# A change to a kernel

A Trainium2 kernel in raw Bass. Each change is traced through the code before it is run; then its result is given, and at the end why.

## The inputs

From the reference program:

~~~python
kernel_name = 'mk_vit_tower_d1_tok_img768_r4_a71a41'
~~~

The reference program's inputs, by name, type and shape:

~~~text
x: float32 [32, 3, 96, 96]
L0_tok_W: float32 [192, 768]
L0_tok_b: float32 [192]
L0_attn_ln1_w: float32 [192]
L0_attn_ln1_b: float32 [192]
L0_attn_ln2_w: float32 [192]
L0_attn_ln2_b: float32 [192]
L0_attn_decay: float32 [192]
L0_attn_first: float32 [192]
L0_attn_Wk_a: float32 [192, 192]
L0_attn_Wv_a: float32 [192, 192]
L0_attn_Wr_a: float32 [192, 192]
L0_attn_Wo_a: float32 [192, 192]
L0_attn_Wk_f: float32 [768, 192]
L0_attn_Wv_f: float32 [192, 768]
L0_attn_Wr_f: float32 [192, 192]
L0_ffn_norm1_w: float32 [192]
L0_ffn_norm1_b: float32 [192]
L0_ffn_qkv_w: float32 [576, 192]
L0_ffn_qkv_b: float32 [576]
L0_ffn_proj_w: float32 [192, 192]
L0_ffn_proj_b: float32 [192]
L0_ffn_norm2_w: float32 [192]
L0_ffn_norm2_b: float32 [192]
L0_ffn_w_gate: float32 [192, 8]
L0_ffn_W1: float32 [8, 192, 768]
L0_ffn_b1: float32 [8, 768]
L0_ffn_W2: float32 [8, 768, 192]
L0_ffn_b2: float32 [8, 192]
~~~

## The kernel

This version passes the check below. Parts that the changes do not touch are left out, as marked.

~~~python
from contextlib import ExitStack
import concourse.bass as bass
from concourse import mybir
F32 = mybir.dt.float32
I32 = mybir.dt.int32
U32 = mybir.dt.uint32
ALU = mybir.AluOpType
ACT = mybir.ActivationFunctionType
AX = mybir.AxisListType
B, NT, C = 32, 36, 192
TOK = B * NT
PD = 768
KP = PD // 128
G = 4
GI = B // G
GT = GI * NT
T = 96
GTILES = GT // T
TILES = TOK // T
C1 = C - 128
HID = 768
HB = HID // 128
NH, HD = 12, 16
HS = 3
NS = NH // HS
HW = HD + 1
SW = HS * HW
E = 8
MT = (2 * TOK + E * 127) // 128
FULL = 2 * TOK // 128
EPS = 1e-5
FAR = -1e38
WHOLE = 1.5 * 2.0 ** 30
CI = 16
IC = CI + CI // 2
PITCH = NT + 1
WL = IC * PITCH + 1
WS = WL + 1
WN = IC * NT
CONST = [("ident", 128), ("iota", 128), ("before", T), ("ones", T), ("head0", 8), ("head1", 4),
         ("slab", C), ("slot", MT + 1), ("token", TILES), ("spare", 1), ("keep", E * TILES),
         ("tile", TILES), ("power", 6)]
CHAN = ["ln1_w", "ln1_b", "ln2_w", "ln2_b", "n1_w", "n1_b", "n2_w", "n2_b", "decay", "first",
        "q_b", "k_b", "v_b"]
def offsets(parts):
    at, out = 0, {}
    for name, n in parts:
        out[name] = (at, n)
        at += n
    return out, at
CAT, CN = offsets(CONST)
VAT = {name: 2 * i for i, name in enumerate(CHAN)}
ORDER = """
# ... lines 54 to 70 left out
def schedule():
    return [tuple(int(x) if x.isdigit() and not (i == 1 and s[:5] in ("stats", "apply") or s[:4] == "turn" and i == 1) else x
                  for i, x in enumerate(s.split(":"))) for s in ORDER.split()]
WKV_PARTS = 7
WARM = 4
ON_ACT = ""
def kvr_blocks(w):
    return range(1) if w == 1 else range(2)
def kf_blocks(half):
    return range(HB // 2 * half, HB // 2 * (half + 1))
# ... lines 81 to 96 left out
        return [("vt", t) for t in tiles]
    if kind in ("s", "pt", "pv", "ot"):
        return [(kind, x)]
    if kind == "proj":
        return [("proj", t) for t in tiles]
    if kind == "logits":
        return [("lg", x)]
    return []
def moe_jobs():
    out = [("rank",), ("gturn",)] + [("b2", t) for t in range(0, TILES, 2)] + [("list",)]
    out += [("xt", 0), ("xt", 1), ("h", 0, 0), ("h", 0, 1)]
    for j in range(MT):
        if j + 1 < MT:
            out += [("h", j + 1, 0), ("h", j + 1, 1)]
        if j + 2 < MT:
            out.append(("xt", j + 2))
        out.append(("y", j))
    return out
def build(nc, xp, chan, const, tokw, tokb, kvrw, wow, kfw, rfw, vfw, qkvw, projw, projb, gatew,
          w1a, w1b, w2, b2, out):
    STEPS = schedule()
    JOBS = [j for s in STEPS for j in jobs_of(s)] + moe_jobs()
    NBANK = 8
    PLACE = {j: (n % NBANK, n // NBANK) for n, j in enumerate(JOBS)}
    LNS = [s[1:] for s in STEPS if s[0] == "stats"]
    APPLIED = [s[1:] for s in STEPS if s[0] == "apply"]
    BY_ACT = [s for s in APPLIED if f"{s[0]}{s[1]}" in ON_ACT.split()]
    BY_DVE = [s for s in APPLIED if s not in BY_ACT]
    TURNED = [s[1:] for s in STEPS if s[0] == "turn"]
    assert LNS and len(set(JOBS)) == len(JOBS)
    ctx = ExitStack()
    with ctx:
        def sb(name, shape, dt=F32):
            return ctx.enter_context(nc.sbuf_tensor(name, shape, dt))
        def sem(name):
            return ctx.enter_context(nc.semaphore(name))
        ARENA = 2 * E * HID + E * HB * C
        arena = sb("arena", [128, ARENA])
        at = [0]
        def carve(n):
            at[0] += n
            assert at[0] <= ARENA
            return arena[:, at[0] - n:at[0]]
        K, KU, V, ER = ([carve(WS) for _ in range(2)] for _ in range(4))
        W, MF, MB, E1F, E1B, E2F, E2B, EVF, EVB = (carve(WS) for _ in range(9))
        P3 = carve(3 * WN)
        Z = [carve(WN) for _ in range(2)]
        TOKW = carve(KP * C)
        WOWODD = carve(C)
        W1A = arena[:, 0:E * HID].rearrange("p (e n) -> p e n", e=E)
        W1B = arena[:, E * HID:2 * E * HID].rearrange("p (e n) -> p e n", e=E)
        W2 = arena[:, 2 * E * HID:ARENA].rearrange("p (e n) -> p e n", e=E)
        patch = sb("patch", [128, G * KP * GT])
        XP = patch[:, :].rearrange("p (n k t) -> p n k t", n=TILES, k=KP)
        KE = [patch[:, i * GI * NH * NT:(i + 1) * GI * NH * NT] for i in range(2)]
        ffn = sb("ffn", [128, HB * GT + GTILES * C + 2 * HID])
        KF = ffn[:, 0:HB * GT].rearrange("p (m t) -> p m t", m=HB)
        TH = ffn[:, HB * GT:HB * GT + GTILES * C].rearrange("p (t c) -> p t c", t=GTILES)
        KFW = ffn[:, HB * GT + GTILES * C:].rearrange("p (b n) -> p b n", b=2)
        KVRW = sb("kvrw", [128, 2, 3 * C])
        WOW = sb("wow", [128, 2, C])
        rvw = sb("rvw", [128, 2 * HID])
        RFW = rvw[:, 0:2 * C].rearrange("p (b n) -> p b n", b=2)
        VFW = rvw[:, 2 * C:2 * C + HB * C].rearrange("p (m n) -> p m n", m=HB)
        QKVW = sb("qkvw", [128, 2, 3 * C])
        PROJW = sb("projw", [128, 2, C])
        HTB = KVRW[:, :, :].rearrange("p b n -> p (b n)").rearrange("p (r b t) -> p r b t", r=2, b=2)
        GATEW = sb("gatew", [128, 2, E])
        CH = sb("chans", [128, 2 * len(CHAN)])
        WU = sb("wu", [128, 4])
        KB = sb("kb", [128, NH])
        CO = sb("consts", [128, CN])
        TOKB = sb("tokb_s", [T, C])
        B2 = sb("b2_s", [T, C])
        H = sb("h", [T, TILES, C])
        X = sb("x", [T, TILES, C])
        XH = sb("xh", [T, 2 * GTILES, C])
        HT = sb("ht", [128, 2, 2, GT])
        ST = sb("st", [T, TILES, 6])
        MV = sb("mv", [T, TILES, 2])
        VA = sb("va", [T, G, 2, GTILES])
        RS = sb("rs", [T, G, 2, GTILES])
        NB = {k: sb("nb_" + k, [T, G, 2, GTILES]) for k in "a2bg"}
        SHIFT = sb("shift", [T, TILES])
        QT = sb("qt", [128, 2, 2, GT + 32])
        KT = sb("kt", [128, 2, GT])
        VT = sb("vt", [T, GTILES, NH, HW])
        vs_ = sb("vs", [128, GI * NS * SW])
        VS = vs_[0:HS * NT, :].rearrange("p (i c) -> p i c", i=GI)
        S = sb("s", [128, 2, NH * NT])
        MX = sb("mx", [128, 2, NH])
        RI = sb("ri", [128, 2, NH])
        PT = sb("pt", [108, 2, 512])
        O = sb("o", [128, 2, C])
        OT = sb("ot", [128, 2, 2, GT])
        LG = sb("lg", [T, TILES, E])
        TOP = sb("top", [T, TILES, E])
        TIX = sb("tix", [T, TILES, E], U32)
        banks = ctx.enter_context(nc.psum_tensor("banks", [128, NBANK, 512], F32))
        names = ["chan", "const", "tokw", "tokb", "kvrw", "wow", "kfw", "rfw", "vfw", "qkvw", "projw",
                 "gatew", "b2", "w1a", "w1b", "w2"]
        loaded = {n: sem("loaded_" + n) for n in names}
        patch_loaded = [sem(f"patch_loaded{t}") for t in range(TILES)]
        bank_full = [sem(f"bank_full{b}") for b in range(NBANK)]
        bank_free = [sem(f"bank_free{b}") for b in range(NBANK)]
        cleared = sem("cleared")
        weights_cleared = sem("weights_cleared")
        dve_step = sem("dve_step")
        act_step = sem("act_step")
        pool_step = sem("pool_step")
# ... lines 207 to 225 left out
        xh_stored = [sem(f"xh_stored{g}") for g in range(G)]
# ... lines 227 to 242 left out
        we_ready = sem("we_ready")
        def full(eng, job):
            b, n = PLACE[job]
            eng.wait_ge(bank_full[b], n + 1)
            return banks[:, b, :]
        def freed(ins, job):
            ins.then_inc(bank_free[PLACE[job][0]], 1)
        def taken(eng, job):
            b, n = PLACE[job]
            eng.wait_ge(bank_free[b], n + 1)
        def const_(name, rows=128):
            a, n = CAT[name]
            return CO[0:rows, a:a + n]
        def chan_(name, b, lo=0, hi=None):
            a = VAT[name] + b
            return CH[lo:(128 if b == 0 else C1) if hi is None else hi, a:a + 1]
        def turned_(eng, kind, g):
            for b in range(2):
                taken(eng, ("turn", kind, g, b))
        def normalised(eng, step):
            if step in BY_ACT:
                eng.wait_ge(xh_scaled, BY_ACT.index(step) + 1)
            else:
                eng.wait_ge(xh_ready, BY_DVE.index(step) + 1)
        def xh_free(eng, kind, g):
            k = APPLIED.index((kind, g))
            earlier = [i for i in range(k) if APPLIED[i][1] % 2 == g % 2]
            if earlier:
                kk, gg = APPLIED[earlier[-1]]
                full(eng, ("turn", kk, gg, 1))
                if kk == "g":
                    eng.wait_ge(xh_stored[gg], 16)
        class Chain:
            def __init__(self, eng, s):
                self.eng, self.s, self.n = eng, s, 0
            def then(self, ins):
                self.n += 1
                ins.then_inc(self.s, 1)
            def settle(self):
                self.eng.wait_ge(self.s, self.n)
            def step(self, ins):
                self.then(ins)
                self.settle()
        def used(eng):
            return eng.value_load(USED[0:1, 0:1], min_val=FULL, max_val=MT)
        def pair(a):
            return range(a, min(a + 2, MT))
        def bc(ap, shape):
            return ap.to_broadcast(shape)
        def here(x):
            return x[:, 1:1 + IC * PITCH].rearrange("p (i t) -> p i t", t=PITCH)[:, :, 0:NT]
        def before(x):
            return x[:, 0:IC * PITCH].rearrange("p (i t) -> p i t", t=PITCH)[:, :, 0:NT]
        def behind(x):
            return x[:, 2:2 + IC * PITCH].rearrange("p (i t) -> p i t", t=PITCH)[:, :, 0:NT]
        def dense(x):
            return x.rearrange("p (i t) -> p i t", t=NT)
        def group_tiles(g):
            return range(GTILES * g, GTILES * (g + 1))
        rat = [0]
        def rcarve(n):
            rat[0] += n
            assert rat[0] <= G * KP * GT
            return patch[0:T, rat[0] - n:rat[0]]
        NC2 = 2 * TILES
        NACT = 8
        ONEB = rcarve(NC2 * 128).rearrange("p (i b) -> p i b", b=128)
        RT = rcarve(NC2 * 2 * MT).rearrange("p (i a) -> p i a", a=2 * MT)
        AA = rcarve(NC2 * MT).rearrange("p (i a) -> p i a", a=MT)
        GM = rcarve(TILES * T).rearrange("p (t k) -> p t k", t=TILES)
        qat = {"q": 0, "k": 0}
        def qcarve(n, where="q"):
            whole = QT[:, :, :, :].rearrange("p a b t -> p (a b t)") if where == "q" else KT[:, :, :].rearrange("p b t -> p (b t)")
            qat[where] += n
            assert qat[where] <= whole.shape[1]
            return whole[:, qat[where] - n:qat[where]]
        MK, TMP = (qcarve(2 * TILES * E)[0:T].rearrange("p (c e t) -> p c e t", c=2, e=E) for _ in range(2))
        M12, CUM, EXC, GF, GF2, SF = (qcarve(TILES * E)[0:T] for _ in range(6))
        GFT = qcarve(T)[0:T]
        IXF, DD, TE, END, BASE, SL, AQ, BB = (qcarve(NC2)[0:T] for _ in range(8))
        TG = qcarve(2 * NC2, "k")[0:T].rearrange("p (i c) -> p i c", c=2)
        EJC = qcarve(MT * E, "k")[0:T].rearrange("p (j e) -> p j e", e=E)
        EJ = qcarve(MT, "k")[0:T]
        assert MT <= 32 and 128 * 9 >= TOK
        fat = [0]
        def fcarve(n):
            fat[0] += n
            assert fat[0] <= ffn.shape[1]
            return ffn[:, fat[0] - n:fat[0]]
        XG = [vs_[:, C * i:C * (i + 1)] for i in range(3)]
        YG = [S[:, i, 0:C] for i in range(2)]
        XT = [fcarve(256).rearrange("p (b t) -> p b t", b=2) for _ in range(2)]
        LST = fcarve(2 * MT)
        LT2 = fcarve(2 * MT).rearrange("p (a j) -> p a j", a=2)
        IG, IS, EJI = (fcarve(MT).bitcast(I32) for _ in range(3))
        USED = fcarve(1).bitcast(I32)
        HST = [fcarve(HID) for _ in range(2)]
        WE = [x.rearrange("p (b n) -> p b n", b=2) for x in (rvw[:, :], fcarve(2 * HID))]
        v_dram = nc.dram_tensor("v_scratch", [TOK, NH * HW], F32).ap()
        xh_dram = nc.dram_tensor("xh_scratch", [TOK, C], F32).ap()
        block = ctx.enter_context(nc.Block())
        @block.sync
        def _(sp):
            def load(name, dst, src):
                sp.dma_start(dst, src).then_inc(loaded[name], 16)
            load("tokw", TOKW, tokw)
            for t in range(TILES):
                sp.dma_start(XP[:, t], xp[t]).then_inc(patch_loaded[t], 16)
                if t == 0:
                    load("tokb", TOKB[:, :], tokb)
                    load("chan", CH[:, :], chan)
                if t == 1:
                    load("const", CO[:, :], const)
                if t == 4:
                    for b in range(2):
                        thirds = kvrw[:, b, :].rearrange("p (w c) -> p w c", w=3)
                        load("kvrw", KVRW[:, b, 0:3 * 128].rearrange("p (w c) -> p w c", w=3), thirds[:, :, 0:128])
                        load("kvrw", KVRW[:, b, 3 * 128:].rearrange("p (w c) -> p w c", w=3), thirds[:, :, 128:C])
            load("wow", WOW[:, 0, :], wow[:, 0, :])
            load("wow", WOW[0:C1, 1, :], wow[0:C1, 1, :])
            load("wow", WOWODD[C1:128, :], wow[C1:128, 1, :])
            load("kfw", KFW, kfw)
            load("rfw", RFW, rfw)
            load("vfw", VFW, vfw)
            for b in range(2):
                rows = 128 if b == 0 else C1
                thirds = qkvw[0:rows, b, :].rearrange("p (w c) -> p w c", w=3)
                load("qkvw", QKVW[0:rows, b, 0:256].rearrange("p (w c) -> p w c", w=2), thirds[:, 0:2, 0:128])
                load("qkvw", QKVW[0:rows, b, 256:384].rearrange("p (w c) -> p w c", w=2), thirds[:, 0:2, 128:C])
                load("qkvw", QKVW[0:rows, b, 384:], thirds[:, 2, :])
            load("projw", PROJW[:, 0, :], projw[:, 0, :])
            load("projw", PROJW[0:C1, 1, :], projw[0:C1, 1, :])
            load("projw", PROJW[C1:C1 + 1, 1, :], projb[0:1, :])
            load("projw", PROJW[C1 + 1:128, 1, :], projw[C1 + 1:128, 1, :])
            load("gatew", GATEW[:, :, :], gatew)
            load("b2", B2[:, :], b2)
            wo_seen = n_experts = 0
            def experts(upto):
                nonlocal n_experts
                for e in range(n_experts, upto):
                    load("w1a", W1A[:, e, :], w1a[:, e, :])
                    load("w1b", W1B[0:C1 + 1, e, :], w1b[:, e, :])
                    load("w2", W2[:, e, :], w2[:, e, :])
                n_experts = upto
            for step in STEPS:
                kind, g = step[0], step[-1]
                if kind == "apply" and step[1] == "g":
                    normalised(sp, step[1:])
                    sp.dma_start(xh_dram[GT * g:GT * (g + 1), :].rearrange("(t p) c -> p t c", p=T),
                                 XH[:, GTILES * (g % 2):GTILES * (g % 2 + 1), :]).then_inc(xh_stored[g], 16)
                if kind == "vt":
                    sp.wait_ge(ones_set, 1)
                    for t in group_tiles(g):
                        taken(sp, ("vt", t))
                    sp.dma_start(v_dram[GT * g:GT * (g + 1), :].rearrange("(t p) c -> p t c", p=T),
                                 VT[:, :, :, :].rearrange("p t h x -> p t (h x)")).then_inc(v_stored[g], 16)
                if kind == "vl":
                    half = step[1]
                    sp.wait_ge(v_stored[g], 16)
                    if g:
                        full(sp, ("pv", GI // 2 * (g - 1) + 2 * half + 1))
                    images = slice(4 * half, 4 * half + 4)
                    src = v_dram[GT * g:GT * (g + 1), :].rearrange("(i t) c -> t i c", t=NT)[:, images, :]
                    for h in range(HS):
                        sp.dma_start(VS[NT * h:NT * (h + 1), images, :], src).then_inc(v_loaded[2 * g + half], 16)
                if kind == "wo":
                    wo_seen += 1
                if kind == "pt" and wo_seen == G:
                    if n_experts == 0:
                        full(sp, ("wo", TILES - 1))
                        full(sp, ("wo", TILES - GTILES - 1))
                    full(sp, step)
                    experts((g + 1) * E // (G * GI // 2))
            sp.wait_ge(index_ready, 1)
            for t in range(0, TILES, 2):
                taken(sp, ("b2", t))
            sp.dma_start(out[0:TOK, :].rearrange("(t p) c -> p t c", p=T), H[:, :, :]).then_inc(base_stored, 16)
            sp.dma_start(out[TOK:TOK + 128, :], O[:, 0, :]).then_inc(base_stored, 16)
            sp.wait_ge(base_stored, 32)
            sp.wait_ge(all_added, 1)
        @block.gpsimd
        def _(pool):
# ... lines 425 to 432 left out
            pool.sem_inc(cleared, 1)
            ch.then(pool.memset(HT[C1:128, :, 1, :], 0.0))
            ch.then(pool.memset(QKVW[C1:128, 1, :], 0.0))
            ch.then(pool.memset(WOW[C1:128, 1, :], 0.0))
            ch.then(pool.memset(OT[C1:128, :, 1, :], 0.0))
            ch.then(pool.memset(QT[C1:128, :, 1, 0:GT], 0.0))
            ch.settle()
            ch.step(pool.memset(WOWODD[0:C1, :], 0.0))
            pool.sem_inc(weights_cleared, 1)
            ch.step(pool.memset(OT[C1:C1 + 1, :, 1, :], 1.0))
            pool.memset(VT[:, :, :, HD:HW], 1.0).then_inc(ones_set, 1)
            nstat = 0
            for step in STEPS:
                kind, g = step[0], step[-1]
                if kind == "stats":
                    n = 2 if step[1] in "ab" else 1
                    pool.wait_ge(var_ready, nstat + 1)
                    src = VA[:, g, 0:n, :].rearrange("p a t -> p (a t)")
                    dst = RS[:, g, 0:n, :].rearrange("p a t -> p (a t)")
                    pool.tensor_tensor(dst, src, const_("power", T)[:, 0:n * GTILES], ALU.pow).then_inc(rstd_ready, 1)
                    nstat += 1
            pool.wait_ge(list_ready, 1)
            for g in range(G):
                pool.wait_ge(xh_stored[g], 16)
            def gather(j):
                if j >= 3:
                    full(pool, ("xt", j - 3))
                pool.indirect_dma_start(XG[j % 3], None, xh_dram[:, :],
                                        bass.IndirectOffsetOnAxis(ap=IG[:, j:j + 1], axis=0)).then_inc(gathered[j % 3], 16)
            def scatter(j):
                taken(pool, ("y", j))
                if j == 0:
                    pool.wait_ge(index_ready, 1)
                    pool.wait_ge(base_stored, 32)
                else:
                    pool.wait_ge(scattered, 16 * j)
                pool.indirect_dma_start(out[:, :], bass.IndirectOffsetOnAxis(ap=IS[:, j:j + 1], axis=0),
                                        YG[j % 2], None, compute_op=ALU.add).then_inc(scattered, 16)
            for j in range(3):
# ... lines 472 to 477 left out
            def gathers(a):
                if a < MT:
                    with pool.If(n_used > a):
                        for j in (a + 1, a + 2):
                            if j < MT:
                                gather(j)
            def done(n):
                pool.wait_ge(scattered, 16 * n)
                pool.sem_inc(all_added, 1)
            def rest(a):
                if a >= MT:
                    return done(MT)
                with pool.If(n_used > a):
                    gathers(a + 2)
                    for j in pair(a):
                        scatter(j)
                    rest(a + 2)
                with pool.Else():
                    done(a)
# ... lines 497 to 501 left out
        def _(act):
            ch = Chain(act, act_step)
            A = act.activation
            act.wait_ge(loaded["chan"], 16)
            act.wait_ge(cleared, 1)
            affine = {"a": ("ln1_w", "ln1_b"), "2": ("ln2_w", "ln2_b"), "b": ("n1_w", "n1_b"), "g": ("n2_w", "n2_b")}
            for step in STEPS:
# ... lines 509 to 544 left out
                            def dst(x):
                                return here(x)[lo:hi, cols, :]
# ... lines 547 to 557 left out
                if kind == "wexp":
                    for what in EXPS[step[2]:step[2] + 1]:
# ... lines 560 to 566 left out
                        else:
                            x = here(E1F if what == "e1f" else E1B)
                            ch.step(A(x[:, 0:CI, :], x[:, 0:CI, :], ACT.Exp, bias=WU[:, 0:1]))
                            A(x[:, CI:IC, :], x[:, CI:IC, :], ACT.Exp, bias=WU[:, 1:2]).then_inc(exp_ready, 1)
                if kind == "kf":
                    if ffs(STEPS, g):
# ... lines 573 to 581 left out
                if kind == "rv":
                    t = step[1]
                    gg, i = divmod(t, GTILES)
                    if ffs(STEPS, gg):
                        act.wait_ge(h_ready, ffs(STEPS, gg)[1])
                    ps = full(act, ("rv", t))
                    A(TH[0:T, i, :], ps[0:T, 0:C], ACT.Tanh, scale=0.5).then_inc(th_ready, 1)
                if kind == "qk":
                    if g >= 2:
# ... lines 591 to 616 left out
                if kind == "vm":
                    half = step[1]
                    act.wait_ge(v_loaded[2 * g + half], 16 * HS)
                    for h in range(HS):
                        v = VS[:, 4 * half:4 * half + 4, :].rearrange("p i (s x) -> p i s x", s=NS)[:, :, :, HW * h:HW * (h + 1)]
                        A(v, v, ACT.Copy, scale=const_("slab", HS * NT)[:, HD * h:HD * h + 1]).then_inc(v_masked[2 * g + half], 1)
                if kind == "exp":
                    p = step[1]
                    taken(act, ("s", p))
                    A(S[:, p % 2, :], S[:, p % 2, :], ACT.Exp, scale=HD ** -0.5).then_inc(p_ready, 1)
                if kind == "pt":
                    p = step[1]
# ... lines 629 to 633 left out
                if kind == "ot":
# ... lines 635 to 640 left out
                    for b in range(2):
                        rows = 128 if b == 0 else C1
                        src = ps[0:rows, 128 * b:128 * b + 128].rearrange("p (a q) -> p a q", a=2)[:, :, 0:NT]
                        dst = OT[0:rows, gg % 2, b, 2 * NT * q:2 * NT * (q + 1)].rearrange("p (a q) -> p a q", a=2)
                        ins = A(dst, src, ACT.Identity, bias=chan_("v_b", b))
                        if b == 1:
                            freed(ins, job)
            act.wait_ge(top_ready, 1)
            A(DD[:, 0:TILES], DD[:, 0:TILES], ACT.Exp).then_inc(e2_ready, 1)
            ps = full(act, ("gturn",))
            freed(A(GFT[:, :], ps[0:T, 0:T], ACT.Copy), ("gturn",))
            taken(act, ("gturn",))
            for t in range(TILES):
                A(GM[:, t, :], GFT[:, :], ACT.Copy, scale=const_("tile", T)[:, t:t + 1]).then_inc(gm_ready, 1)
            act.wait_ge(bb_ready, 1)
            for i in range(NACT):
                A(ONEB[:, i, :], const_("iota", T), ACT.Abs, bias=BB[:, i:i + 1], scale=-1.0).then_inc(apart_ready, 1)
            for i in range(NACT):
                act.wait_ge(apart_ready, i + 1)
                A(ONEB[:, i, :], ONEB[:, i, :], ACT.Relu, bias=1.0, scale=-1.0).then_inc(table2_ready, 1)
            act.wait_ge(index_ready, 1)
            def turned(j):
                job = ("xt", j)
                ps = full(act, job)
                if j >= 2:
                    full(act, ("h", j - 2, 1))
                A(XT[j % 2][:, 0, :], ps[:, 0:128], ACT.Identity, bias=chan_("n2_b", 0), scale=chan_("n2_w", 0))
                freed(A(XT[j % 2][0:C1, 1, :], ps[0:C1, 128:256], ACT.Identity, bias=chan_("n2_b", 1), scale=chan_("n2_w", 1)), job)
            def gelu(j):
                if j >= 2:
                    full(act, ("y", j - 2))
                for i in range(2):
                    job = ("h", j, i)
                    ps = full(act, job)
                    freed(A(HST[j % 2][:, 384 * i:384 * (i + 1)], ps[:, 0:384], ACT.Gelu), job)
            turned(0)
            turned(1)
            gelu(0)
            for j in range(1, FULL):
                gelu(j)
                if j + 1 < MT:
                    turned(j + 1)
            n_used = used(act)
            def rest(a):
                if a < MT:
                    with act.If(n_used > a):
                        for j in pair(a):
                            gelu(j)
                            if j + 1 < MT:
                                turned(j + 1)
                        rest(a + 2)
            rest(FULL)
        @block.vector
        def _(dve):
            ch = Chain(dve, dve_step)
            TTR, TS, STT, CP, RED = dve.tensor_tensor, dve.tensor_scalar, dve.scalar_tensor_tensor, dve.tensor_copy, dve.tensor_reduce
            dve.memset(O[:, :, :], 0.0).then_inc(warm_ready, 1)
            dve.wait_ge(loaded["chan"], 16)
            dve.wait_ge(cleared, 1)
            ch.step(TS(WU[:, 0:4], CH[:, VAT["decay"]:VAT["decay"] + 4], 1.0 / NT, None, ALU.mult))
# ... lines 701 to 703 left out
            dve.sem_inc(wu_ready, 1)
            dve.wait_ge(loaded["const"], 16)
            for b, heads in ((0, 8), (1, 4)):
                TS(KB[:, 8 * b:8 * b + heads], const_(f"head{b}"), CH[:, VAT["k_b"] + b:VAT["k_b"] + b + 1], None, ALU.mult).then_inc(kb_ready, 1)
            dve.wait_ge(loaded["tokb"], 16)
            def tok(t):
                ps = full(dve, ("tok", t))
                freed(TTR(H[:, t, :], ps[0:T, 0:C], TOKB[:, :], ALU.add), ("tok", t))
# ... lines 712 to 731 left out
            def apply(kind, g):
# ... lines 733 to 735 left out
                mean = MV[:, GTILES * g:GTILES * (g + 1), 0]
                STT(NB[kind][:, g, 0:m, :], RS[:, g, 0:m, :], -1.0, bc(mean.unsqueeze(1), [T, m, GTILES]), ALU.mult, ALU.mult).then_inc(nb_ready, 1)
                if (kind, g) in BY_ACT:
                    return
# ... lines 740 to 746 left out
            def ready(ins):
                ins.then_inc(diff_ready, 1)
            def exped(n):
                dve.wait_ge(exp_ready, n)
# ... lines 751 to 802 left out
            def wo(g):
                for i, t in enumerate(group_tiles(g)):
                    ps = full(dve, ("wo", t))
                    freed(STT(X[:, t, :], H[:, t, :], RS[:, g, 0, i:i + 1], ps[0:T, 0:C], ALU.mult, ALU.add), ("wo", t))
                for t in group_tiles(g):
                    taken(dve, ("wo", t))
            def hx(g):
                sl = slice(GTILES * g, GTILES * (g + 1))
                ch.step(TTR(H[:, sl, :], H[:, sl, :], X[:, sl, :], ALU.add))
            nth = [0]
            def rv(t):
                ps = full(dve, ("rv", t))
                nth[0] += 1
                dve.wait_ge(th_ready, nth[0])
                freed(STT(TH[0:T, t % GTILES, :], TH[0:T, t % GTILES, :], 1.0, ps[0:T, C:2 * C], ALU.add, ALU.mult), ("rv", t))
            def ff(g):
                for i, t in enumerate(group_tiles(g)):
                    taken(dve, ("rv", t))
                    ch.then(STT(H[:, t, :], TH[0:T, i, :], 0.5, H[:, t, :], ALU.mult, ALU.add))
                ch.settle()
                dve.sem_inc(h_ready, 1)
            def score(p):
                ps = full(dve, ("s", p))[:, 0:NH * NT].rearrange("p (h k) -> p h k", h=NH)
                e = S[:, p % 2, :].rearrange("p (h k) -> p h k", h=NH)
                ch.step(RED(MX[:, p % 2, :], ps, AX.X, ALU.max))
                if p >= 2:
                    full(dve, ("pt", p - 2))
                freed(TTR(e, ps, bc(MX[:, p % 2, :].unsqueeze(2), [128, NH, NT]), ALU.subtract), ("s", p))
            def weighted(p):
                ps = full(dve, ("pv", p))[:, 0:NS * SW].rearrange("p (h x) -> p h x", x=HW)
                ch.step(dve.reciprocal(RI[:, p % 2, :], ps[:, :, HD]))
                if p >= 2:
                    full(dve, ("ot", p - 2))
                freed(TTR(O[:, p % 2, :].rearrange("p (h d) -> p h d", h=NH), ps[:, :, 0:HD],
                          bc(RI[:, p % 2, :].unsqueeze(2), [128, NH, HD]), ALU.mult), ("pv", p))
            def proj(g):
                for i, t in enumerate(group_tiles(g)):
                    ps = full(dve, ("proj", t))
                    freed(STT(X[:, t, :], H[:, t, :], RS[:, g, 0, i:i + 1], ps[0:T, 0:C], ALU.mult, ALU.add), ("proj", t))
                for t in group_tiles(g):
                    taken(dve, ("proj", t))
            def base(g):
                ch.step(TTR(SHIFT[:, GTILES * g:GTILES * (g + 1)], NB["a"][:, g, 0, :], NB["b"][:, g, 0, :], ALU.add))
                for t in group_tiles(g):
                    ch.then(STT(H[:, t, :], H[:, t, :], SHIFT[:, t:t + 1], X[:, t, :], ALU.add, ALU.add))
            def logits(g):
                ps = full(dve, ("lg", g))[0:T, 0:GTILES * E].rearrange("p (t e) -> p t e", e=E)
                freed(CP(LG[:, GTILES * g:GTILES * (g + 1), :], ps), ("lg", g))
                taken(dve, ("lg", g))
                for t in group_tiles(g):
                    ch.then(dve.max(TOP[:, t, :], LG[:, t, :]))
                ch.settle()
                for t in group_tiles(g):
                    ch.then(dve.max_index(TIX[:, t, :], TOP[:, t, :], LG[:, t, :]))
                ch.settle()
# ... lines 858 to 885 left out
            def te(x):
                return x.rearrange("p (t e) -> p t e", e=E)
# ... lines 888 to 914 left out
            et = lambda x: x.rearrange("p (e t) -> p e t", e=E)
            freed(TTR(et(SF), et(ps[0:T, 0:T]), bc(BASE[:, 0:E].unsqueeze(2), [T, E, TILES]), ALU.add), ("rank",))
            taken(dve, ("rank",))
            ch.step(TTR(TMP, MK, bc(et(SF).unsqueeze(1), [T, 2, E, TILES]), ALU.mult))
            ch.step(RED(SL.rearrange("p (c t) -> p c t", c=2), TMP.rearrange("p c e t -> p c t e"), AX.X, ALU.add))
            ch.step(TS(AQ, SL, -63.5, WHOLE, ALU.add, ALU.add))
            ch.step(TS(AQ, AQ, WHOLE, None, ALU.subtract))
            ch.step(TTR(BB, SL, AQ, ALU.subtract))
            dve.sem_inc(bb_ready, 1)
            ch.step(TTR(AA, bc(slot[:, 0:MT].unsqueeze(1), [T, NC2, MT]), bc(AQ.unsqueeze(2), [T, NC2, MT]), ALU.is_equal))
            TTR(RT.rearrange("p i (c a) -> p i c a", c=2), bc(AA.unsqueeze(2), [T, NC2, 2, MT]), bc(TG.unsqueeze(3), [T, NC2, 2, MT]),
                ALU.mult).then_inc(rt_ready, 1)
            for i in range(NACT, NC2, 4):
                TTR(ONEB[:, i:i + 4, :], bc(iota.unsqueeze(1), [T, 4, 128]), bc(BB[:, i:i + 4].unsqueeze(2), [T, 4, 128]),
                    ALU.is_equal).then_inc(table_ready, 1)
            ch.step(TTR(EJC[:, :, :], bc(slot[:, 0:MT].unsqueeze(2), [T, MT, E]), bc(END[:, 0:E].unsqueeze(1), [T, MT, E]), ALU.is_ge))
            ch.step(RED(EJ[:, :], EJC[:, :, :], AX.X, ALU.add))
            ch.then(TS(EJI[0:T, :], EJ[:, :], float(E - 1), None, ALU.min))
            ch.step(TS(USED[0:T, :], END[:, E - 1:E], 1.0 / 128, None, ALU.mult))
            ch.then(dve.memset(O[:, 0, :], 0.0))
            for j in range(2):
                ch.then(dve.memset(XT[j][C1:C1 + 1, 1, :], 1.0))
            def weights(j):
                if j >= 2:
                    full(dve, ("h", j - 2, 1))
                e = dve.value_load(EJI[0:1, j:j + 1], min_val=0, max_val=E - 1)
                we = WE[j % 2]
                ch.then(CP(we[:, 0:1, :], W1A[:, bass.ds(e, 1), :]))
                ch.step(CP(we[0:C1 + 1, 1:2, :], W1B[0:C1 + 1, bass.ds(e, 1), :]))
                dve.sem_inc(we_ready, 1)
            full(dve, ("rv", TILES - 1))
            dve.wait_ge(loaded["w1a"], 16 * E)
            dve.wait_ge(loaded["w1b"], 16 * E)
            weights(0)
            ps = full(dve, ("list",))
            TS(IG[:, :], ps[:, 0:MT], -1.0, 0.0, ALU.add, ALU.max).then_inc(list_ready, 1)
            freed(CP(LST[:, :], ps[:, 0:2 * MT]), ("list",))
            taken(dve, ("list",))
            ch.step(TS(LT2[:, 1, :], LST[:, 0:MT], 0.0, const_("spare"), ALU.is_equal, ALU.mult))
            ch.step(STT(IS[:, :], LST[:, 0:MT], -1.0, LT2[:, 1, :], ALU.add, ALU.add))
            dve.sem_inc(index_ready, 1)
            ch.settle()
            for t in range(0, TILES, 2):
                ps = full(dve, ("b2", t))[0:T, 0:2 * C].rearrange("p (t c) -> p t c", t=2)
                freed(TTR(H[:, t:t + 2, :], ps, H[:, t:t + 2, :], ALU.add), ("b2", t))
                if t == 4:
                    weights(1)
            def gated(j):
                if j + 2 < MT:
                    weights(j + 2)
                if j >= 2:
                    dve.wait_ge(scattered, 16 * (j - 1))
                ps = full(dve, ("y", j))
                freed(TS(YG[j % 2], ps[:, 0:C], LST[:, MT + j:MT + j + 1], None, ALU.mult), ("y", j))
            for j in range(FULL):
                gated(j)
            n_used = used(dve)
            def rest(a):
                if a < MT:
                    with dve.If(n_used > a):
                        for j in pair(a):
                            gated(j)
                        rest(a + 2)
            rest(FULL)
        @block.tensor
        def _(pe):
            ident = const_("ident")
            mm = pe.matmul
            def begin(job):
                b, n = PLACE[job]
                if n:
                    pe.wait_ge(bank_free[b], n)
                return banks[:, b, :]
            def end(ins, job):
                ins.then_inc(bank_full[PLACE[job][0]], 1)
            pe.wait_ge(warm_ready, 1)
            for _ in range(WARM):
                mm(banks[:, NBANK - 1, 0:2 * C], O[:, 0, 0:128], O[:, :, :].rearrange("p b c -> p (b c)"), start=True, stop=True)
            pe.wait_ge(loaded["tokw"], 16)
            tw = TOKW.rearrange("p (k c) -> p k c", k=KP)
            def over_channels(dst, moving, stationary):
                mm(dst, stationary[0], moving[0], start=True, stop=False)
                return mm(dst, stationary[1], moving[1], start=False, stop=True)
            def w_(wt, lo, hi):
                return wt[:, 0, lo:hi], wt[:, 1, lo:hi]
            def h_(g, lo, hi, ht=HT):
                return ht[:, g % 2, 0, lo:hi], ht[:, g % 2, 1, lo:hi]
            seen = set()
            def need(*ns):
                for n in ns:
                    if n not in seen:
                        pe.wait_ge(loaded[n], 16 * {"kvrw": 4, "wow": 3, "qkvw": 6, "projw": 4}.get(n, 1))
                        seen.add(n)
            for step in STEPS:
# ... lines 1009 to 1050 left out
                elif kind == "rv":
# ... lines 1052 to 1056 left out
                    if i == 0:
                        pe.wait_ge(kf_ready, HB * (nth + 1))
                    for m in range(HB):
                        ins = mm(ps[0:T, C:2 * C], KF[:, m, T * i:T * (i + 1)], VFW[:, m, :], start=(m == 0), stop=(m == HB - 1))
# ... lines 1061 to 1098 left out
                elif kind == "pv":
# ... lines 1100 to 1102 left out
                    gg, q = divmod(p, GI // 2)
                    pe.wait_ge(v_masked[2 * gg + q // 2], HS)
                    for s in range(NS):
                        for a in range(2):
# ... lines 1107 to 1115 left out
                elif kind == "proj":
# ... lines 1117 to 1119 left out
                    for i, t in enumerate(group_tiles(g)):
                        ps = begin(("proj", t))
                        o0 = OT[:, g % 2, 0, T * i:T * (i + 1)]
                        o1 = OT[:, g % 2, 1, T * i:T * (i + 1)]
                        end(over_channels(ps[0:T, 0:C], w_(PROJW, 0, C), (o0, o1)), ("proj", t))
                elif kind == "logits":
                    need("gatew")
                    turned_(pe, "g", g)
                    ps = begin(("lg", g))
                    for i in range(GTILES):
                        ins = over_channels(ps[0:T, E * i:E * (i + 1)], w_(GATEW, 0, E), h_(g, T * i, T * (i + 1)))
                    end(ins, ("lg", g))
            pe.wait_ge(mask_ready, 1)
            ps = begin(("rank",))
            mm(ps[0:T, 0:TILES * E], const_("before", T), M12[:, :], start=True, stop=False)
            pe.wait_ge(mask_ready, 2)
            mm(ps[0:T, 0:TILES * E], const_("ones", T), EXC[:, :], start=False, stop=True)
            end(mm(ps[0:T, T:T + E], const_("ones", T), CUM.rearrange("p (e t) -> p e t", e=E)[:, :, TILES - 1], start=True, stop=True), ("rank",))
            pe.wait_ge(gf_ready, 1)
            ps = begin(("gturn",))
            end(pe.transpose(ps[0:T, 0:T], GF[:, :], ident[0:T, 0:T]), ("gturn",))
            need("b2")
            for t in range(0, TILES, 2):
                pe.wait_ge(gm_ready, t + 2)
                ps = begin(("b2", t))
                mm(ps[0:T, 0:C], GM[:, t, :], B2[:, :], start=True, stop=True)
                end(mm(ps[0:T, C:2 * C], GM[:, t + 1, :], B2[:, :], start=True, stop=True), ("b2", t))
            ps = begin(("list",))
            pe.wait_ge(rt_ready, 1)
            for i in range(NC2):
                if i < NACT:
                    pe.wait_ge(table2_ready, i + 1)
                elif i % 4 == 0:
                    pe.wait_ge(table_ready, (i - NACT) // 4 + 1)
                ins = mm(ps[:, 0:2 * MT], ONEB[:, i, :], RT[:, i, :], start=(i == 0), stop=(i == NC2 - 1))
            end(ins, ("list",))
            for n in ("w1a", "w1b", "w2"):
                pe.wait_ge(loaded[n], 16 * E)
            def tile_expert(j):
                return pe.value_load(EJI[0:1, j:j + 1], min_val=0, max_val=E - 1)
            def turn_tokens(j):
                pe.wait_ge(gathered[j % 3], 16 * (j // 3 + 1))
                ps = begin(("xt", j))
                pe.transpose(ps[:, 0:128], XG[j % 3][:, 0:128], ident)
                end(pe.transpose(ps[0:C1, 128:256], XG[j % 3][:, 128:C], ident), ("xt", j))
            def up(j):
                taken(pe, ("xt", j))
                if j == 0:
                    pe.wait_ge(index_ready, 1)
                pe.wait_ge(we_ready, j + 1)
                for i in range(2):
                    ps = begin(("h", j, i))
                    for k in range(3):
                        at_ = 384 * i + 128 * k
                        h = ps[:, 128 * k:128 * (k + 1)]
                        mm(h, WE[j % 2][:, 0, at_:at_ + 128], XT[j % 2][:, 0, :], start=True, stop=False)
                        ins = mm(h, WE[j % 2][0:C1 + 1, 1, at_:at_ + 128], XT[j % 2][0:C1 + 1, 1, :], start=False, stop=True)
                    end(ins, ("h", j, i))
                if j < FULL:
                    expert[j] = tile_expert(j)
            def down(j):
                e = expert[j] if j < FULL else tile_expert(j)
                ps = begin(("y", j))
                for k in range(HB):
                    if k % 3 == 0:
                        taken(pe, ("h", j, k // 3))
                    ins = mm(ps[:, 0:C], HST[j % 2][:, 128 * k:128 * (k + 1)], W2[:, bass.ds(e, 1), C * k:C * (k + 1)],
                             start=(k == 0), stop=(k == HB - 1))
                end(ins, ("y", j))
            expert = {}
            turn_tokens(0)
# ... lines 1191 to 1193 left out
            def ahead(j):
                if j + 1 < MT:
                    up(j + 1)
                if j + 2 < MT:
                    turn_tokens(j + 2)
# ... lines 1199 to 1201 left out
            def rest(a):
                if a >= MT:
                    down(MT - 1)
                    return
                with pe.If(n_used > a):
                    ahead(a - 1)
                down(a - 1)
                with pe.If(n_used > a):
                    if a + 1 < MT:
                        ahead(a)
                        down(a)
                    rest(a + 2)
            rest(FULL)
EXPS = ("e1f", "e2f", "e1b", "e2b", "p")
def ffs(steps, g):
    order = [s[-1] for s in steps if s[0] == "ff"]
    n = order.index(g)
    return (order[n - 1], n) if n else None
# ... lines 1220 to 1232 left out
def kernel(**inputs):
# ... lines 1234 to 1237 left out
    def blocks(w):
        return np.stack([w[0:128], np.concatenate([w[128:192], w[128:192]])], 1)
    def rows(v, n):
        return np.broadcast_to(v, (n, len(v)))
    qb = a["L0_ffn_qkv_b"]
# ... lines 1243 to 1257 left out
    arrays = {
# ... lines 1259 to 1266 left out
        "b2": np.tile(a["L0_ffn_b2"], (TILES, 1)),
# ... lines 1268 to 1270 left out
    for name, v in arrays.items():
        data["in_" + name] = np.ascontiguousarray(v)
        args[name] = nc.dram_tensor("in_" + name, v.shape, F32, kind="ExternalInput").ap()
    args["out"] = nc.dram_tensor("out_0", (TOK + 128, C), F32, kind="ExternalOutput").ap()
# ... lines 1275 to 1278 left out
~~~

## The check

Each version is built for the chip and then run in the instruction-level simulator with its race detector on. The run must end, and the outputs must be finite and agree with the reference within bounds. A version can fail by a data race, a semaphore race, a deadlock, NaN or inf, wrong values, a read of memory that it has not written, or a refusal by the build. The simulator fills memory that was never written with NaN and refuses most reads of bytes that still belong to an earlier tile.

## Change 1, to the kernel above

~~~diff
--- before.py
+++ after.py
@@ -103,7 +103,7 @@
         return [("lg", x)]
     return []
 def moe_jobs():
-    out = [("rank",), ("gturn",)] + [("b2", t) for t in range(0, TILES, 2)] + [("list",)]
+    out = [("rank",), ("gturn",)] + [("b2", t) for t in range(0, TILES, 2)] + [("b1",), ("list",)]
     out += [("xt", 0), ("xt", 1), ("h", 0, 0), ("h", 0, 1)]
     for j in range(MT):
         if j + 1 < MT:
@@ -144,7 +144,9 @@
         TOKW = carve(KP * C)
         WOWODD = carve(C)
         W1A = arena[:, 0:E * HID].rearrange("p (e n) -> p e n", e=E)
-        W1B = arena[:, E * HID:2 * E * HID].rearrange("p (e n) -> p e n", e=E)
+        W1B = arena[:, E * HID:E * HID + E * HID // 2].rearrange("p (e n) -> p e n", e=E)
+        B1ROWS = arena[0:E * HB, E * HID + E * HID // 2:E * HID + E * HID // 2 + 128]
+        B1 = arena[:, 2 * E * HID - E * HB:2 * E * HID].rearrange("p (e m) -> p e m", e=E)
         W2 = arena[:, 2 * E * HID:ARENA].rearrange("p (e n) -> p e n", e=E)
         patch = sb("patch", [128, G * KP * GT])
         XP = patch[:, :].rearrange("p (n k t) -> p n k t", n=TILES, k=KP)
@@ -194,7 +196,7 @@
         TIX = sb("tix", [T, TILES, E], U32)
         banks = ctx.enter_context(nc.psum_tensor("banks", [128, NBANK, 512], F32))
         names = ["chan", "const", "tokw", "tokb", "kvrw", "wow", "kfw", "rfw", "vfw", "qkvw", "projw",
-                 "gatew", "b2", "w1a", "w1b", "w2"]
+                 "gatew", "b2", "w1a", "w1b", "b1", "w2"]
         loaded = {n: sem("loaded_" + n) for n in names}
         patch_loaded = [sem(f"patch_loaded{t}") for t in range(TILES)]
         bank_full = [sem(f"bank_full{b}") for b in range(NBANK)]
@@ -271,7 +273,7 @@
                 kk, gg = APPLIED[earlier[-1]]
                 full(eng, ("turn", kk, gg, 1))
                 if kk == "g":
-                    eng.wait_ge(xh_stored[gg], 16)
+                    eng.wait_ge(xh_stored[gg], 32)
         class Chain:
             def __init__(self, eng, s):
                 self.eng, self.s, self.n = eng, s, 0
@@ -329,7 +331,7 @@
             fat[0] += n
             assert fat[0] <= ffn.shape[1]
             return ffn[:, fat[0] - n:fat[0]]
-        XG = [vs_[:, C * i:C * (i + 1)] for i in range(3)]
+        XG = [vs_[:, 256 * i:256 * (i + 1)] for i in range(3)]
         YG = [S[:, i, 0:C] for i in range(2)]
         XT = [fcarve(256).rearrange("p (b t) -> p b t", b=2) for _ in range(2)]
         LST = fcarve(2 * MT)
@@ -337,9 +339,9 @@
         IG, IS, EJI = (fcarve(MT).bitcast(I32) for _ in range(3))
         USED = fcarve(1).bitcast(I32)
         HST = [fcarve(HID) for _ in range(2)]
-        WE = [x.rearrange("p (b n) -> p b n", b=2) for x in (rvw[:, :], fcarve(2 * HID))]
+        WE = [rvw[:, 0:HID + HID // 2 + HB], fcarve(HID + HID // 2 + HB)]
         v_dram = nc.dram_tensor("v_scratch", [TOK, NH * HW], F32).ap()
-        xh_dram = nc.dram_tensor("xh_scratch", [TOK, C], F32).ap()
+        xh_dram = nc.dram_tensor("xh_scratch", [TOK, 256], F32).ap()
         block = ctx.enter_context(nc.Block())
         @block.sync
         def _(sp):
@@ -381,15 +383,20 @@
                 nonlocal n_experts
                 for e in range(n_experts, upto):
                     load("w1a", W1A[:, e, :], w1a[:, e, :])
-                    load("w1b", W1B[0:C1 + 1, e, :], w1b[:, e, :])
+                    for r in range(2):
+                        load("w1b", W1B[C1 * r:C1 * (r + 1), e, :], w1b[0:C1, e, HID // 2 * r:HID // 2 * (r + 1)])
                     load("w2", W2[:, e, :], w2[:, e, :])
+                if n_experts == 0:
+                    load("b1", B1ROWS, w1b[C1, :, :].rearrange("e (m p) -> (e m) p", p=128))
                 n_experts = upto
             for step in STEPS:
                 kind, g = step[0], step[-1]
                 if kind == "apply" and step[1] == "g":
                     normalised(sp, step[1:])
-                    sp.dma_start(xh_dram[GT * g:GT * (g + 1), :].rearrange("(t p) c -> p t c", p=T),
-                                 XH[:, GTILES * (g % 2):GTILES * (g % 2 + 1), :]).then_inc(xh_stored[g], 16)
+                    rows = xh_dram[GT * g:GT * (g + 1), :].rearrange("(t p) c -> p t c", p=T)
+                    xh = XH[:, GTILES * (g % 2):GTILES * (g % 2 + 1), :]
+                    sp.dma_start(rows[:, :, 0:C], xh).then_inc(xh_stored[g], 16)
+                    sp.dma_start(rows[:, :, C:256], xh[:, :, 128:C]).then_inc(xh_stored[g], 16)
                 if kind == "vt":
                     sp.wait_ge(ones_set, 1)
                     for t in group_tiles(g):
@@ -453,7 +460,7 @@
                     nstat += 1
             pool.wait_ge(list_ready, 1)
             for g in range(G):
-                pool.wait_ge(xh_stored[g], 16)
+                pool.wait_ge(xh_stored[g], 32)
             def gather(j):
                 if j >= 3:
                     full(pool, ("xt", j - 3))
@@ -665,14 +672,17 @@
                 if j >= 2:
                     full(act, ("h", j - 2, 1))
                 A(XT[j % 2][:, 0, :], ps[:, 0:128], ACT.Identity, bias=chan_("n2_b", 0), scale=chan_("n2_w", 0))
-                freed(A(XT[j % 2][0:C1, 1, :], ps[0:C1, 128:256], ACT.Identity, bias=chan_("n2_b", 1), scale=chan_("n2_w", 1)), job)
+                freed(A(XT[j % 2][:, 1, :], ps[:, 128:256], ACT.Identity, bias=chan_("n2_b", 1, 0, 128), scale=chan_("n2_w", 1, 0, 128)), job)
             def gelu(j):
                 if j >= 2:
                     full(act, ("y", j - 2))
                 for i in range(2):
                     job = ("h", j, i)
                     ps = full(act, job)
-                    freed(A(HST[j % 2][:, 384 * i:384 * (i + 1)], ps[:, 0:384], ACT.Gelu), job)
+                    for m in range(3 * i, 3 * i + 3):
+                        ins = A(HST[j % 2][:, 128 * m:128 * (m + 1)], ps[:, 128 * (m % 3):128 * (m % 3 + 1)], ACT.Gelu,
+                                bias=WE[j % 2][:, HID + HID // 2 + m:HID + HID // 2 + m + 1])
+                    freed(ins, job)
             turned(0)
             turned(1)
             gelu(0)
@@ -932,19 +942,22 @@
             ch.then(TS(EJI[0:T, :], EJ[:, :], float(E - 1), None, ALU.min))
             ch.step(TS(USED[0:T, :], END[:, E - 1:E], 1.0 / 128, None, ALU.mult))
             ch.then(dve.memset(O[:, 0, :], 0.0))
-            for j in range(2):
-                ch.then(dve.memset(XT[j][C1:C1 + 1, 1, :], 1.0))
             def weights(j):
                 if j >= 2:
                     full(dve, ("h", j - 2, 1))
                 e = dve.value_load(EJI[0:1, j:j + 1], min_val=0, max_val=E - 1)
                 we = WE[j % 2]
-                ch.then(CP(we[:, 0:1, :], W1A[:, bass.ds(e, 1), :]))
-                ch.step(CP(we[0:C1 + 1, 1:2, :], W1B[0:C1 + 1, bass.ds(e, 1), :]))
+                h1 = HID + HID // 2
+                ch.then(CP(we[:, 0:HID].unsqueeze(1), W1A[:, bass.ds(e, 1), :]))
+                ch.then(CP(we[:, HID:h1].unsqueeze(1), W1B[:, bass.ds(e, 1), :]))
+                ch.step(CP(we[:, h1:h1 + HB].unsqueeze(1), B1[:, bass.ds(e, 1), :]))
                 dve.sem_inc(we_ready, 1)
             full(dve, ("rv", TILES - 1))
             dve.wait_ge(loaded["w1a"], 16 * E)
-            dve.wait_ge(loaded["w1b"], 16 * E)
+            dve.wait_ge(loaded["w1b"], 32 * E)
+            ps = full(dve, ("b1",))
+            freed(CP(B1.rearrange("p e m -> p (e m)"), ps[:, 0:E * HB]), ("b1",))
+            taken(dve, ("b1",))
             weights(0)
             ps = full(dve, ("list",))
             TS(IG[:, :], ps[:, 0:MT], -1.0, 0.0, ALU.add, ALU.max).then_inc(list_ready, 1)
@@ -1144,6 +1157,9 @@
                 ps = begin(("b2", t))
                 mm(ps[0:T, 0:C], GM[:, t, :], B2[:, :], start=True, stop=True)
                 end(mm(ps[0:T, C:2 * C], GM[:, t + 1, :], B2[:, :], start=True, stop=True), ("b2", t))
+            pe.wait_ge(loaded["b1"], 16)
+            ps = begin(("b1",))
+            end(pe.transpose(ps[:, 0:E * HB], B1ROWS, ident[0:E * HB, 0:E * HB]), ("b1",))
             ps = begin(("list",))
             pe.wait_ge(rt_ready, 1)
             for i in range(NC2):
@@ -1153,28 +1169,30 @@
                     pe.wait_ge(table_ready, (i - NACT) // 4 + 1)
                 ins = mm(ps[:, 0:2 * MT], ONEB[:, i, :], RT[:, i, :], start=(i == 0), stop=(i == NC2 - 1))
             end(ins, ("list",))
-            for n in ("w1a", "w1b", "w2"):
-                pe.wait_ge(loaded[n], 16 * E)
+            for n, k in (("w1a", 1), ("w1b", 2), ("w2", 1)):
+                pe.wait_ge(loaded[n], 16 * k * E)
             def tile_expert(j):
                 return pe.value_load(EJI[0:1, j:j + 1], min_val=0, max_val=E - 1)
             def turn_tokens(j):
                 pe.wait_ge(gathered[j % 3], 16 * (j // 3 + 1))
                 ps = begin(("xt", j))
                 pe.transpose(ps[:, 0:128], XG[j % 3][:, 0:128], ident)
-                end(pe.transpose(ps[0:C1, 128:256], XG[j % 3][:, 128:C], ident), ("xt", j))
+                end(pe.transpose(ps[:, 128:256], XG[j % 3][:, 128:256], ident), ("xt", j))
             def up(j):
                 taken(pe, ("xt", j))
                 if j == 0:
                     pe.wait_ge(index_ready, 1)
                 pe.wait_ge(we_ready, j + 1)
-                for i in range(2):
-                    ps = begin(("h", j, i))
-                    for k in range(3):
-                        at_ = 384 * i + 128 * k
-                        h = ps[:, 128 * k:128 * (k + 1)]
-                        mm(h, WE[j % 2][:, 0, at_:at_ + 128], XT[j % 2][:, 0, :], start=True, stop=False)
-                        ins = mm(h, WE[j % 2][0:C1 + 1, 1, at_:at_ + 128], XT[j % 2][0:C1 + 1, 1, :], start=False, stop=True)
-                    end(ins, ("h", j, i))
+                we, xt = WE[j % 2], XT[j % 2]
+                ps = [begin(("h", j, i)) for i in range(2)]
+                for m in range(HB):
+                    mm(ps[m // 3][:, 128 * (m % 3):128 * (m % 3 + 1)], we[:, 128 * m:128 * (m + 1)], xt[:, 0, :], start=True, stop=False)
+                for k in range(3):
+                    for i in range(2):
+                        r = slice(C1 * i, C1 * (i + 1))
+                        ins = mm(ps[i][:, 128 * k:128 * (k + 1)], we[r, HID + 128 * k:HID + 128 * (k + 1)], xt[r, 1, :], start=False, stop=True)
+                        if k == 2:
+                            end(ins, ("h", j, i))
                 if j < FULL:
                     expert[j] = tile_expert(j)
             def down(j):
~~~

### Trace

1. The diff, in order.
   - `moe_jobs` gains `("b1",)` before `("list",)`, so every later job moves on one bank.
   - `W1B` halves to 3072 columns of all 128 partitions. New arena views are `B1ROWS` (48 partitions × 128) and `B1` (128 × 48).
   - The semaphore `loaded["b1"]` is added.
   - The `xh_stored` targets go from 16 to 32.
   - `XG` slots become 256 wide, `WE` becomes two flat buffers of 1158 columns, and `xh_scratch` rows become 256 wide.
   - SP splits each w1b load in two, loads `B1ROWS` once, and stores xh with two DMAs.
   - ACT's `turned` writes all 128 partitions of XT block 1. `gelu` becomes three activations per bank with a bias column from `WE[j % 2]`.
   - DVE drops the ones-row memset, copies three pieces in `weights`, and evacuates `b1`.
   - PE transposes `B1ROWS`, widens the second xt transpose, and reorders `up` into six opening matmuls followed by six closing ones.

2. Arena layout. E·HID = 6144, so W1A is 0..6143 and W1B is 6144..9215. B1ROWS is 9216..9343, B1 is 12240..12287, and W2 starts at 12288. Nothing overlaps. The first expert load still follows `full(sp, ("wo", TILES - 1))`, the gate that already covered W1A and W2 on all 128 partitions. Part of wkv is left out, so its last reader of rows 65..127 is not visible here.

3. Load counts. w1b now has two DMAs per expert, 16·2·8 = 256. DVE waits for `32 * E` = 256, and PE for `16 * k * E` with k = 2, also 256. B1ROWS adds 16 to its own semaphore, and PE waits for 16. Only full totals are waited on, as the Trainium skill's DMA page requires.

4. xh. The first store fills columns 0..191 and the second fills 192..255 with `xh[:, :, 128:C]`, 64 columns. Both add 16, and both kinds of waiter ask for 32. The gather therefore reads only written bytes. XG ends at column 768 of 1632 in `vs_`, which fits.

5. Could the added job deadlock? After rank, gturn and six b2 jobs, b1 takes rank's bank and list takes gturn's. Rank is freed by the DVE add into SF, gturn by ACT's copy into GFT. DVE has already issued `table_ready` when it reaches `full(dve, ("b1",))`, and PE's b1 waits on nothing later in DVE's order. DVE frees b1, then list, then the b2 jobs, so xt 0 gets b2(0)'s bank. For h, the bank's user eight jobs back is `h(j-2, ...)`, freed by gelu(j-2). No cycle appears.

6. New operands. The b1 transpose has K = 48, output 128 × 48, and a 48 × 48 identity. `chan_("n2_b", 1, 0, 128)` needs rows 64..127 of CH. All of CH is loaded, but the host array is built in the omitted part of `kernel`, so its duplicate rows cannot be confirmed. W1B rows 64..127 hold HID columns 384..767, which matches `we[r, HID + 128 * k ...]` for i = 1.

7. Row tiles in `up`. The closing matmuls use partitions 0..63 into bank i = 0 and 64..127 into bank i = 1. Two different half-array row tiles never target one bank, so the row-tile collision in the Trainium skill's PSUM page is avoided.

8. Does accumulation survive the new order? For bank i = 0 the opening matmuls are m = 0 (columns 0..127), m = 1 (128..255) and m = 2 (256..383), all `start=True`. The Trainium skill's PSUM page says a starting matmul clears the written-bits of its whole 2 KiB bank over the quadrants it writes, here all four.
   - After m = 0, bits are set on 0..127.
   - After m = 1, only on 128..255.
   - After m = 2, only on 256..383.

   The closing `start=False` matmul for k = 0 meets clear bits and overwrites, as does k = 1; only k = 2 adds. Bank i = 1 repeats this with m = 3..5. Two thirds of each hidden tile lose the contribution of channels 0..127. On a chip that gives finite wrong values on every tile. The old loop closed each column block before opening the next.

9. Who still reads `WE[j % 2]` when it is refilled? Earlier only PE read it, so `weights(j)` waits for `full(dve, ("h", j - 2, 1))`, PE's last matmul of that tile. Now ACT reads it as well: `bias=WE[j % 2][:, HID + HID // 2 + m:...]`, columns 1152..1157.

10. First trip. PE finishes up(0) and raises `bank_full` for ("h", 0, 1).
    - ACT in gelu(0) waits for that same value, then runs m = 3, 4, 5, reading columns 1155..1157 of WE[0].
    - DVE in gated(0) calls weights(2), waits for that same value, then runs `CP(we[:, h1:h1 + HB]...)` into columns 1152..1157 of WE[0].

    Is there a wait from ACT to DVE in between? `freed(ins, job)` raises `bank_free`, but weights has no `taken` on h. DVE's next wait that could imply gelu(0) is `full(dve, ("y", 0))`, and it comes after weights(2). Nothing orders the read against the write.

11. A middle trip, j = 5. gated(5) calls weights(7) into WE[1] after ("h", 5, 1) is full. Before that, DVE waited for y(4), which implies gelu(4) only. up(5) reused h(3)'s banks, which implies gelu(3) only. gelu(5) stays unordered. At j = 22, the last tile for which `j + 2 < MT` holds when all 25 run, the pair is gelu(22) against weights(24), just as open.

12. Reverse direction: DVE's bias copy precedes `we_ready`, PE waits on that before up(j), and ACT waits on PE's bank. The read after the write is therefore ordered; only the write after the read is open. XT keeps its old order, because `turned` waits for the PE readers through `full(act, ("h", j - 2, 1))`.

13. Weighing. Two faults stand: the lost partial sums of step 8, and the unordered ACT read and DVE write of the bias columns in WE. Both arise on every schedule from tile 0. The outputs are compared after the run, while the race detector meets the conflict during it, at weights(2) against gelu(0). The expected first failure is a data race, with wrong values behind it.

Verdict before the run: it fails with a data race (chance of passing: 3 in 100).

### Result

The version failed with a data race.

~~~text
RaceCondition: Single-core race (core 0)
WRITE(arena) without proper synchronization with prior op WRITE(arena) that updates loaded_b1 to 16, but this WRITE only waited on loaded_b1 >= 0. Both are SDMA packets (numbered per (queue, engine) ring, over the whole run, in the order their producers registered them): prior is packets on HWDGE queue of SP (qSPDynamicHW) engines 0,1,2,3,4,5,6,7,8,9,10,11,12,13,14,15 (#45 on engine 0); current is packets on HWDGE queue of SP (qSPDynamicHW) engines 0,1,2,3,4,5,6,7,8,9,10,11,12,13,14,15 (#50 on engine 0): same ring (engine 0), but no packet from #45 up to (not including) #50 carries DMB or WB,  [cut]
Prior Instruction I-106 :  SP DMACopy wait:S[bank_full4]>=12 out=[dt.float32@arena_set+9216:[[21504, 48], [1, 128]]] in=[dt.float32@in_w1b_set+393216:[[128, 48], [1, 128]]] queue=qSPDynamicHW mode=Copy oob_is_err=True cce_op=AluOpType.bypass single_packet=False ant_dge_precooked=True  update:S[loaded_b1]+=16
Current Instruction I-114 :  SP DMACopy out=[dt.float32@arena_set+9216:[[21504, 48], [1, 128]]] in=[dt.float32@in_w1b_set+393216:[[128, 48], [1, 128]]] queue=qSPDynamicHW mode=Copy oob_is_err=True cce_op=AluOpType.bypass single_packet=False ant_dge_precooked=True  update:S[loaded_b1]+=16
~~~

## Trying a fix

The message, cut after "DMB or WB", names two SP writes of `B1ROWS` at arena column 9216: I-106 (#45) and I-114 (#50). With E = 8 and G * GI // 2 = 16, pair 0 calls `experts(0)`. It loads no expert, yet the added `if n_experts == 0:` loads b1 and leaves `n_experts` at 0. Pair 1 calls `experts(1)`: four expert loads, then b1 again, and no wait between the two b1 writes. Step 3 counted one load. A repair has to load b1 once, so the test also asks for a non-zero `upto`; a wait would leave a needless second write. Two faults the trace already found are mended too: step 8's lost sums, by closing each column block before its bank starts another, and steps 9 to 11's bias race, by waiting in `weights` for ACT's release.

~~~diff
--- before.py
+++ after.py
@@ -387,5 +387,5 @@
                         load("w1b", W1B[C1 * r:C1 * (r + 1), e, :], w1b[0:C1, e, HID // 2 * r:HID // 2 * (r + 1)])
                     load("w2", W2[:, e, :], w2[:, e, :])
-                if n_experts == 0:
+                if n_experts == 0 and upto:
                     load("b1", B1ROWS, w1b[C1, :, :].rearrange("e (m p) -> (e m) p", p=128))
                 n_experts = upto
@@ -945,5 +945,5 @@
             def weights(j):
                 if j >= 2:
-                    full(dve, ("h", j - 2, 1))
+                    taken(dve, ("h", j - 2, 1))
                 e = dve.value_load(EJI[0:1, j:j + 1], min_val=0, max_val=E - 1)
                 we = WE[j % 2]
@@ -1186,7 +1186,8 @@
                 we, xt = WE[j % 2], XT[j % 2]
                 ps = [begin(("h", j, i)) for i in range(2)]
-                for m in range(HB):
-                    mm(ps[m // 3][:, 128 * (m % 3):128 * (m % 3 + 1)], we[:, 128 * m:128 * (m + 1)], xt[:, 0, :], start=True, stop=False)
                 for k in range(3):
+                    for i in range(2):
+                        m = 3 * i + k
+                        mm(ps[i][:, 128 * k:128 * (k + 1)], we[:, 128 * m:128 * (m + 1)], xt[:, 0, :], start=True, stop=False)
                     for i in range(2):
                         r = slice(C1 * i, C1 * (i + 1))
~~~

`B1ROWS` is now written once, at `experts(1)`, and its semaphore ends at the awaited 16. Each bank finishes one column block before the next start clears its bits. `taken` on h covers ACT's three bias reads and, through ACT's own wait, PE's reads. gelu(j) needs y(j - 2) only, so gated(j) waiting for it makes no cycle. What stays open is the omitted host code: rows 64 to 127 of `chan` must repeat the channels. Chance of passing: 80 in 100.

The patched version passed the check.

The pass confirms the three hunks together, off the chip; none ran alone. The guard cures the repeated load. `taken` also holds the W1A and W1B copies, which only PE reads; the six-matmul opening run is given up. "No wait between" is false: `full(sp, step)` stands there, though not on `loaded["b1"]`. "needs y(j - 2) only" omits `full(act, job)` for h. "ACT's three bias reads" is short: ACT makes six bias reads per tile, three per bank, and `taken` on the second bank covers all six. `ORDER` is left out, but the message's two b1 writes show that pair 0 reached the load, since only its call leaves the counter at zero.

## Why change 1 failed

The deciding rule, which the message applies, is that two DMA writes to the same bytes are not ordered by sharing a ring; where both are kept, the later must be issued only once its engine knows the first complete, by a wait on it or one that implies it. Before the change the zero test guarded only `full` waits, harmless when repeated. On a chip both writes carry the same data, so their order changes nothing; PE's wait for 16 could be met by a mix of both loads' increments, with some engine's rows of `B1ROWS` not yet landed when PE transposes them.

The trace in hindsight. The forecast was right, but by a wrong cause. The deciding steps, 9 to 11, name the WE bias columns, while the message names the B1ROWS load.

Step 1, "loads `B1ROWS` once": twice. Step 3, "adds 16 to its own semaphore": 32 in all, so "Only full totals are waited on" fails for b1. Step 5, "the bank's user eight jobs back is `h(j-2, ...)`": true from j = 3; for j = 2 it is xt 0 and xt 1, for j = 0 and 1 b2 jobs. Step 13, "the race detector meets the conflict during it, at weights(2) against gelu(0)": it stopped at I-114. Its "Two faults stand" leaves out the third, the repeated load.

The WE race and the lost sums follow from the code, but no run showed either; the patched version removes both, with `taken` in `weights` and with each column block closed before its bank opens the next. Steps 2 and 6 rested partly on left-out lines.

To carry over. When a one-time load is put behind a progress counter's zero test, run the first calls by hand and check whether a call can leave the counter at zero. Then count the increments on the load's semaphore.
